# A change to a kernel

A Trainium2 kernel in raw Bass. Each change is traced through the code before it is run; then its result is given, and at the end why.

## The inputs

From the reference program:

~~~python
kernel_name = 'mk_xattn_ffn_d1_seqx_r4_bff9a6'
~~~

The reference program's inputs, by name, type and shape:

~~~text
x: float32 [8, 112, 256]
ctx_1024: float32 [8, 375, 256]
mask_Bx1xSxS2_ff0: float32 [8, 1, 112, 375]
L0_xattn_wo_w: float32 [256, 256]
L0_xattn_wo_b: float32 [256]
L0_ffn_gw: float32 [256, 32]
L0_ffn_gb: float32 [32]
L0_ffn_w1: float32 [32, 256, 128]
L0_ffn_b1: float32 [32, 128]
L0_ffn_w3: float32 [32, 256, 128]
L0_ffn_b3: float32 [32, 128]
L0_ffn_w2: float32 [32, 128, 256]
L0_ffn_b2: float32 [32, 256]
L0_ffn_sw1: float32 [256, 256]
L0_ffn_sb1: float32 [256]
L0_ffn_sw3: float32 [256, 256]
L0_ffn_sb3: float32 [256]
L0_ffn_sw2: float32 [256, 256]
L0_ffn_sb2: float32 [256]
~~~

## The kernel

This version passes the check below. Parts that the changes do not touch are left out, as marked.

~~~python
from contextlib import ExitStack
import concourse.bass as bass
from concourse import mybir
ALU = mybir.AluOpType
ACT = mybir.ActivationFunctionType
AX = mybir.AxisListType
F32 = mybir.dt.float32
F32R = mybir.dt.float32r
U32 = mybir.dt.uint32
I32 = mybir.dt.int32
P = 128
BANK = 512
HEADS = 16
TOPK = 4
KEEP_GROUPS = 4
GROUPS = 8
EPS = 1e-5
BIG = 3.0e38
def xattn_moe_kernel(nc, x, ctx, mask, wo_w, wo_b, gw, gb, w1, b1, w3, b3, w2, b2,
                     sw1, sb1, sw3, sb3, sw2, sb2, out):
    B, S, D = x.shape
    SK = ctx.shape[1]
    SKE = SK + SK % 2
    KT = 3
    KP = SK // KT
    DH = D // HEADS
    DK = D // P
    E, _, INTER = w1.shape
    VC = 32
    NSH = sw1.shape[1] // INTER
    NE = E + NSH
    GE = E // GROUPS
    T = B * S
    NCH = 2
    CB = B // NCH
    CT = CB * S
    assert KP * KT == SK and INTER == P and DK == 2 and DH == 16 and NSH == 2 and CT <= BANK and B % 2 == 0
    HPQ = 4
    QPB = HEADS // HPQ
    NQ = B * QPB
    RING = 2 * HPQ
    WARM = 6
    POOL_HEADS, DVE_HEADS, ACT_HEADS = (0, 1), (2,), (3,)
    def ring_units():
        units = [("k0", 0), ("q", 0), ("k1", 0)]
        for p in range(NQ + 1):
            if p:
                units += [("prob", HPQ * (p - 1) + j) for j in range(HPQ)]
            units += closing(p)
        return units + [("ctxT", B - 1)]
    def closing(p):
        b, r = p // QPB, p % QPB
        if p < NQ and r < 3 and b + 1 < B:
            return [(("k0", "k1", "q")[r], b + 1)]
        if p < NQ and r == 3 and b:
            return [("ctxT", b - 1)]
        return []
    UNIT = {u: n for n, u in enumerate(ring_units())}
    PART = P
    NBLK = -(-((TOPK * T + E * (PART - 1)) // PART) * PART // P)
    NWORD = -(-NBLK * P // (4 * PART))
    LIM = -(-T // PART)
    SHARES = (4, 2, 2, 2)
    STEP = 32
    N_ZERO = -(-NBLK // 4)
    DR = D + 8
    TAG = D + TOPK
    xs = nc.dram_tensor("expert_rows", (NBLK * P, DR), F32, kind="Internal").ap()
    ys = nc.dram_tensor("expert_out", (TOPK * T + NBLK * P, D), F32, kind="Internal").ap()
    with ExitStack() as st:
        def sb(name, shape, dt=F32):
            return st.enter_context(nc.sbuf_tensor(name, shape, dt))
        def sem(name):
            return st.enter_context(nc.semaphore(name))
        ps = st.enter_context(nc.psum_tensor("ps", [P, 8, BANK], F32))
        ident = sb("ident", [P, P])
# ... lines 77 to 93 left out
        xf = sb("xf", [P, DK, T])
        slot_i = sb("slot_i", [P, NBLK], I32)
        slot = sb("slot", [P, NBLK])
# ... lines 97 to 115 left out
        dve_step2 = sem("dve_step2")
# ... lines 117 to 145 left out
        S_BANK, T_BANK, SUM_BANK, AUX_BANK = 0, HPQ, HPQ + 2, HPQ + 3
        LOGITS = SUM_BANK
        def route(pe, b):
            for k in range(DK):
                ins = nc.tensor.matmul(ps[0:S, LOGITS, b * E:(b + 1) * E], xf[:, k, b * S:(b + 1) * S],
                                       gw_sb[:, k, :], start=(k == 0), stop=(k == DK - 1))
            return ins
        def attention(block, sba):
# ... lines 154 to 174 left out
            def _(sp):
                def load_context(b):
                    sp.dma_start(ctx_sb[:, b % 2], ctx[b].rearrange("(t p) d -> p t d", p=KP)).then_inc(ctx_in[b % 2], 16)
                def load_mask(b):
                    sp.dma_start(mask_sb[:, b % 2], mask[b, 0]).then_inc(mask_in[b % 2], 16)
# ... lines 180 to 189 left out
                sp.dma_start(wo_raw[:], wo_w.rearrange("(t p) d -> p t d", p=P)).then_inc(wo_in, 16)
                sp.dma_start(wob[:], wo_b.rearrange("(o d) -> o d", o=1).to_broadcast([S, D])).then_inc(const_in, 16)
                sp.dma_start(gw_sb[:], gw.rearrange("(t p) e -> p t e", p=P)).then_inc(const_in, 16)
                sp.dma_start(gb_sb[:], gb.rearrange("(o d) -> o d", o=1).to_broadcast([S, E])).then_inc(const_in, 16)
                sp.wait_ge(b2_zero, 1)
                sp.dma_start(b2a[0:E, :], b2).then_inc(const_in, 16)
                sp.dma_start(b2a[E:E + 1, :], sb2.rearrange("(o d) -> o d", o=1)).then_inc(const_in, 16)
                def load_shared():
                    for which, w in ((0, sw1), (1, sw3)):
                        for k in range(DK):
                            sp.dma_start(sw13[:, k, :, which * INTER:(which + 1) * INTER],
                                         w.rearrange("(k p) (t i) -> k p t i", p=P, i=INTER)[k]).then_inc(shared_in, 16)
                    sp.dma_start(sw2s[:], sw2.rearrange("(t p) d -> p t d", p=P)).then_inc(shared_in, 16)
                def load_weights(n):
                    if n < 2 * DK:
                        which, k = n // DK, n % DK
                        sp.dma_start(w13[:, k, :, which * INTER:(which + 1) * INTER],
                                     (w1, w3)[which].rearrange("e (k p) i -> k p e i", p=P)[k]).then_inc(weights_in, 16)
                    else:
                        half = slice((n - 2 * DK) * E // 2, (n - 2 * DK + 1) * E // 2)
                        sp.dma_start(w2s[:, half, :], w2[half].rearrange("e i d -> i e d")).then_inc(weights_in, 16)
                def clear_rows(n):
                    deep = min(4, NBLK - 4 * n)
                    sp.dma_start(xs[4 * n * P:(4 * n + deep) * P, 0:D].rearrange("(p r) d -> p r d", p=P),
                                 zero[:, 0:deep * D].rearrange("p (r d) -> p r d", d=D)).then_inc(xs_zero, 16)
# ... lines 215 to 228 left out
            def _(pool):
                pool.memset(ident[:], 0.0).then_inc(ident_zero, 1)
                pool.wait_ge(ident_zero, 1)
                pool.affine_select(out=ident[:], in_=ident[:], compare_op=ALU.not_equal, fill=1.0, base=0,
# ... lines 233 to 239 left out
                pool.wait_ge(places, 3)
                pool.tensor_copy(slot[:], slot_i[:]).then_inc(places, 1)
                pool.tensor_copy(normed[:, :, TAG], tag_i[:]).then_inc(tags_ok, 1)
                pool.wait_ge(places, 4)
                pool.wait_ge(empty_ok, 1)
                pool.tensor_copy(empty[:, :, 0], slot[:]).then_inc(empty_ok, 1)
                pool.tensor_scalar(empty[:, :, TOPK], slot[:], float(TOPK * T), None, ALU.add).then_inc(empty_ok, 1)
                pool.memset(vaug[:], 0.0).then_inc(values_zero, 1)
                pool.wait_ge(values_zero, 1)
                pool.memset(vaug[:, :, :, :, DH:DH + 1].rearrange("p a t h c -> p (a t h) c"), 1.0).then_inc(ones_ok, 1)
                pool.wait_ge(ones_ok, 1)
                def values(b):
                    pool.wait_ge(ctx_in[b % 2], 16 * (b // 2 + 1))
                    if b >= 2:
                        pool.wait_ge(valued, QPB * (b - 1))
                    pool.tensor_copy(vaug[:, b % 2, :, :, 0:DH],
                                     ctx_sb[:, b % 2].rearrange("p t (h c) -> p t h c", c=DH)).then_inc(values_ok, 1)
# ... lines 257 to 267 left out
            def _(pe):
                def warm(n, bank=SUM_BANK):
                    for _ in range(n):
                        nc.tensor.matmul(ps[:, bank, :].rearrange("p (r c) -> p r c", c=P), ident[:],
                                         ident[:].unsqueeze(1).to_broadcast([P, BANK // P, P]), start=True, stop=True)
                def bank_of(unit):
                    n = UNIT[unit]
                    if n >= 2:
                        pe.wait_ge(ring_read, n - 1)
                    return ps[:, T_BANK + n % 2, :]
                def turn_keys(b, t):
                    bank = bank_of((f"k{t}", b))
                    if t == 0:
                        pe.wait_ge(ctx_in[b % 2], 16 * (b // 2 + 1))
                    for c in range(KT):
                        ins = nc.tensor.transpose(bank[:, c * KP:(c + 1) * KP], ctx_sb[:, b % 2, c, t * P:(t + 1) * P],
                                                  ident[0:KP, 0:KP])
                    ins.then_inc(ring_full, 1)
                def turn_queries(b):
                    bank = bank_of(("q", b))
                    pe.wait_ge(q_ok, b + 1)
                    for t in range(DK):
                        ins = nc.tensor.transpose(bank[:, t * S:(t + 1) * S], normed[:, b, t * P:(t + 1) * P],
                                                  ident[0:S, 0:S])
                    ins.then_inc(ring_full, 1)
                def turn_att(b):
                    bank = bank_of(("ctxT", b))
                    pe.wait_ge(att_ok, 2 * b + 2)
                    for k in range(DK):
                        ins = nc.tensor.transpose(bank[:, k * S:(k + 1) * S], att[:, k * P:(k + 1) * P], ident[0:S, 0:S])
                    ins.then_inc(ring_full, 1)
# ... lines 299 to 311 left out
                def close(p):
                    for kind, b in closing(p):
                        if kind == "q":
                            turn_queries(b)
                        elif kind == "ctxT":
                            turn_att(b)
                        else:
                            turn_keys(b, int(kind[1]))
                def score(p):
                    b, g = p // QPB, p % QPB
                    if g == 0:
                        pe.wait_ge(ring_read, max(UNIT["q", b], UNIT["k0", b]) + 1)
                    if g == 2:
                        pe.wait_ge(ring_read, UNIT["k1", b] + 1)
                    if p:
                        pe.wait_ge(masked, HPQ * p)
                    for j in range(HPQ):
                        rows = slice(32 * j, 32 * j + 32)
                        nc.tensor.matmul(ps[0:S, S_BANK + j, 0:SK], qT[rows, b % 2, g // 2, g % 2, :],
                                         kT[rows, b % 2, g // 2, :], start=True, stop=True).then_inc(scores, 1)
                def value(p):
                    b, g = p // QPB, p % QPB
# ... lines 334 to 338 left out
                    for c in range(KT):
                        for j in range(HPQ):
                            h = 8 * (g // 2) + 2 * j + g % 2
                            ins = nc.tensor.matmul(ps[32 * j:32 * j + VC, SUM_BANK, g * S:(g + 1) * S],
                                                   vaug[:, b % 2, c, h, :],
                                                   pT[:, (HPQ * p + j) % RING, c * S:(c + 1) * S],
                                                   start=(c == 0), stop=(c == KT - 1))
                    ins.then_inc(valued, 1)
                def turn_sums(b):
                    pe.wait_ge(sums_ok, b + 1)
                    if b:
                        pe.wait_ge(prj_ok, b)
                    else:
                        pe.wait_ge(wo_copied, 1)
                    for g in range(QPB):
                        ins = nc.tensor.transpose(ps[0:S, AUX_BANK, g * P:(g + 1) * P], sums[:, g * S:(g + 1) * S], ident[:])
                    ins.then_inc(turned, 1)
                def project(b):
                    pe.wait_ge(ring_read, UNIT["ctxT", b] + 1)
                    pe.wait_ge(att_ok, 2 * b + 2)
                    for k in range(DK):
                        ins = nc.tensor.matmul(ps[0:S, AUX_BANK, 0:D], attT[:, k, :], woT[:, k, :],
                                               start=(k == 0), stop=(k == DK - 1))
                    ins.then_inc(projected, 1)
# ... lines 363 to 370 left out
                for p in range(NQ + 2):
# ... lines 372 to 375 left out
                    if p == 0:
                        pe.wait_ge(bias_in, 16 * 4)
                        nc.tensor.transpose(ps[:, AUX_BANK, 0:NE], b1r[:], ident[0:NE, 0:NE])
                        nc.tensor.transpose(ps[:, AUX_BANK, P:P + NE], b3r[:], ident[0:NE, 0:NE]).then_inc(bias_T, 1)
                    if p == 1:
                        pe.wait_ge(bias_copied, 2)
                        pe.wait_ge(wo_in, 16)
                        for t in range(DK):
                            for k in range(DK):
                                ins = nc.tensor.transpose(ps[:, AUX_BANK, (k * DK + t) * P:(k * DK + t + 1) * P],
                                                          wo_raw[:, t, k * P:(k + 1) * P], ident[:])
                        ins.then_inc(bias_T, 1)
                    if p % QPB == 0 and p >= 2 * QPB:
# ... lines 389 to 404 left out
                for c, own_batches in ((0, range(0, B // 2)), (1, range(B // 2, B - 1))):
                    pe.wait_ge(xn_ok, own_batches.stop)
                    for k in range(DK):
                        for b in own_batches:
                            at = (b - own_batches.start) * S
                            ins = nc.tensor.transpose(ps[:, 2 * c + k, at:at + S], normed[:, b, k * P:(k + 1) * P], ident[0:S, 0:S])
                        ins.then_inc(xT_full, 1)
                pe.wait_ge(sums_ok, B)
                for b in range(B - 1):
                    if b in (0, B // 2):
                        pe.wait_ge(xf_by_act, 2 if b == 0 else 4)
                    route(pe, b)
            @block.scalar
            def _(act):
                def copy_keys(b, t):
                    n = UNIT[f"k{t}", b]
                    act.wait_ge(ring_full, n + 1)
                    nc.scalar.copy(kT[:, b % 2, t, :], ps[:, T_BANK + n % 2, 0:SK]).then_inc(ring_read, 1)
                def copy_queries(b):
                    n = UNIT["q", b]
                    act.wait_ge(ring_full, n + 1)
                    if b == 0:
                        act.wait_ge(half_ok, 2)
                    for par in range(2):
                        ins = nc.scalar.activation(qT[:, b % 2, :, par, :],
                                                   ps[:, T_BANK + n % 2, 0:DK * S].rearrange("p (t s) -> p t s", t=DK),
                                                   ACT.Copy, scale=half[:, par:par + 1])
                    ins.then_inc(ring_read, 1)
                def copy_att(b):
                    n = UNIT["ctxT", b]
                    act.wait_ge(ring_full, n + 1)
                    nc.scalar.copy(attT[:].rearrange("p k s -> p (k s)"),
                                   ps[:, T_BANK + n % 2, 0:DK * S]).then_inc(ring_read, 1)
                def copy_sums(b):
                    act.wait_ge(valued, QPB * (b + 1))
                    nc.scalar.copy(sums[:], ps[:, SUM_BANK, 0:QPB * S]).then_inc(sums_ok, 1)
                def weigh(n):
                    at = UNIT["prob", n]
                    act.wait_ge(ring_full, at + 1)
                    nc.scalar.activation(pT[:, n % RING, :], ps[0:KP, T_BANK + at % 2, 0:KT * S],
                                         ACT.Exp).then_inc(ring_read, 1)
                def roots(lo, hi, turn):
                    act.wait_ge(var_ok, turn)
                    nc.scalar.activation(std[:, lo:hi], veps[:, lo:hi], ACT.Sqrt).then_inc(std_ok, 1)
                roots(0, 1, 1)
                def lower(p):
                    for j in ACT_HEADS:
                        n = HPQ * p + j
                        act.wait_ge(masked, n + 1)
                        nc.scalar.activation(z[:, n % RING, :], z[:, n % RING, :], ACT.Identity, scale=-1.0,
                                             bias=zmax[:, n % RING:n % RING + 1]).then_inc(by_act, 1)
# ... lines 456 to 459 left out
                for p in range(NQ + 1):
# ... lines 461 to 465 left out
                    for kind, b in closing(p):
                        if kind == "q":
                            copy_queries(b)
                        elif kind == "ctxT":
                            copy_att(b)
                        else:
                            copy_keys(b, int(kind[1]))
                    if p < NQ:
# ... lines 474 to 476 left out
                copy_att(B - 1)
                for n, (lo, hi, k) in enumerate(((0, B // 2, 0), (0, B // 2, 1), (B // 2, B - 1, 0), (B // 2, B - 1, 1))):
                    act.wait_ge(xT_full, n + 1)
                    nc.scalar.copy(xf[:, k, lo * S:hi * S], ps[:, n, 0:(hi - lo) * S]).then_inc(xf_by_act, 1)
                roots(B - 1, B, 4)
            @block.vector
            def _(dve):
                made = {"n": 0}
                def then_wait(ins):
                    made["n"] += 1
                    ins.then_inc(dve_step, 1)
                    dve.wait_ge(dve_step, made["n"])
                def variances(lo, hi):
                    for b in range(lo, hi):
                        ins = nc.vector.bn_aggr(mv[:, b, :], stats[:, b, :])
                    then_wait(ins)
                    nc.vector.tensor_scalar(veps[:, lo:hi], mv[:, lo:hi, 1], EPS, None, ALU.add).then_inc(var_ok, 1)
                def inverses(lo, hi, turn):
                    dve.wait_ge(std_ok, turn)
                    then_wait(nc.vector.reciprocal(rstd[:, lo:hi], std[:, lo:hi]))
                def normalise(b, src, done):
                    nc.vector.tensor_scalar(normed[:, b, 0:D], src[:, b, :], mv[:, b, 0:1], rstd[:, b:b + 1],
                                            ALU.subtract, ALU.mult).then_inc(done, 1)
                def mask_and_max(p):
                    b = p // QPB
                    if p % QPB == 0:
                        dve.wait_ge(mask_in[b % 2], 16 * (b // 2 + 1))
                    for j in range(HPQ):
                        n = HPQ * p + j
                        dve.wait_ge(scores, n + 1)
                        nc.vector.tensor_tensor_reduce(
                            out=z[:, n % RING, :], in0=ps[0:S, S_BANK + j, 0:SK], in1=mask_sb[:, b % 2, :],
                            scale=-1.0 if j in ACT_HEADS else 1.0, scalar=BIG if j in ACT_HEADS else -BIG,
                            op0=ALU.add, op1=ALU.min if j in ACT_HEADS else ALU.max,
                            accum_out=zmax[:, n % RING:n % RING + 1]).then_inc(masked, 1)
                def lower(p):
                    for j in DVE_HEADS:
                        n = HPQ * p + j
                        dve.wait_ge(masked, n + 1)
                        nc.vector.tensor_scalar(z[:, n % RING, :], z[:, n % RING, :], zmax[:, n % RING:n % RING + 1], None,
                                                ALU.subtract).then_inc(by_dve, 1)
                def divide(b):
                    dve.wait_ge(turned, b + 1)
                    then_wait(nc.vector.reciprocal(
                        rsum[:], ps[0:S, AUX_BANK, :].rearrange("s (h c) -> s h c", c=VC)[:, :, DH]))
                    for t in range(DK):
                        nc.vector.tensor_tensor(
                            att[:, t * P:(t + 1) * P].rearrange("s (j e c) -> s e j c", e=2, c=DH),
                            ps[0:S, AUX_BANK, 2 * t * P:2 * (t + 1) * P].rearrange("s (e j c) -> s e j c", e=2, c=VC)[:, :, :, 0:DH],
                            rsum[:, 8 * t:8 * t + 8].rearrange("s (e j) -> s e j", e=2).unsqueeze(3).to_broadcast([S, 2, 4, DH]),
                            ALU.mult).then_inc(att_ok, 1)
                def residual(b):
                    if b == 0:
                        dve.wait_ge(const_in, 16 * 5)
                    dve.wait_ge(projected, b + 1)
                    nc.vector.tensor_tensor(prj[:], ps[0:S, AUX_BANK, 0:D], wob[:], ALU.add).then_inc(prj_ok, 1)
                    dve.wait_ge(prj_ok, b + 1)
                    then_wait(nc.vector.scalar_tensor_tensor(x2[:, b, :], prj[:], 0.0, x_sb[:, b, :], ALU.max, ALU.add))
                    then_wait(nc.vector.bn_stats(stats[:, b, :], x2[:, b, :]))
                dve.wait_ge(ident_ok, 1)
                for par in range(2):
                    nc.vector.tensor_reduce(half[:, par:par + 1],
                                            ident[:].rearrange("p (j o c) -> p o j c", o=2, c=DH)[:, par], AX.XY,
                                            ALU.add).then_inc(half_ok, 1)
                dve.wait_ge(x0_in, 16)
# ... lines 542 to 576 left out
                inverses(B - 1, B, 4)
                normalise(B - 1, x2, xn_ok)
        gate_step = dve_step2
        scale_in = sem("scale_in")
        lmax_ok = sem("lmax_ok")
        probs_ok = sem("probs_ok")
        const_ok = sem("const_ok")
        ones_ok2 = sem("ones_ok2")
        h1_full = sem("h1_full")
        h3_full = sem("h3_full")
        silu_ok = sem("silu_ok")
        hs_ok = sem("hs_ok")
        sel_ok = sem("sel_ok")
        cw_ok = sem("cw_ok")
        ranked = sem("ranked")
        counted = sem("counted")
        cw_turned = sem("cw_turned")
        cwT_ok = sem("cwT_ok")
        shared_done = sem("shared_done")
        acc_ok = sem("acc_ok")
        slots_ok = sem("slots_ok")
        table_ok = sem("table_ok")
        scattered = [sem(f"scattered{r}") for r in range(TOPK)]
        xg_in = [sem(f"xg_in{q}") for q in range(4)]
        xg_turned = sem("xg_turned")
        xgT_ok = sem("xgT_ok")
        up_done = sem("up_done")
        biased = sem("biased")
        silued = sem("silued")
        h_ok = sem("h_ok")
        h_turned = sem("h_turned")
        hT_ok = sem("hT_ok")
        down_done = sem("down_done")
        y_ok = sem("y_ok")
        marks_in = sem("marks_in")
        to_ok = sem("to_ok")
        y_sent = [sem(f"y_sent{q}") for q in range(4)]
        rows_in = [[sem(f"rows_in{r}_{c}") for c in range(SHARES[r])] for r in range(TOPK)]
        summed = sem("summed")
        out_sent = sem("out_sent")
        def experts(block, sbe):
            b13 = sbe("b13", [P, E, 2 * INTER])
            ones = sbe("ones", [S, P], F32R)
            earlier = sbe("earlier", [S, S], F32R)
# ... lines 621 to 635 left out
            sel = sbe("sel", [S, B, E], F32R)
            best = sbe("best", [S, B, 8])
            above = sbe("above", [S, B, E])
            equal = sbe("equal", [S, B, E])
            n_above = sbe("n_above", [S, B])
            prefix = sbe("prefix", [S, B, E])
            restart = sbe("restart", [S, B, E])
            restart_g = sbe("restart_g", [S, B, GROUPS])
            cw = sbe("cw", [S, B, NE])
            count1 = sbe("count1", [P, 4 * NWORD])
            copies = sbe("copies", [P, TOPK])
            full = sbe("full", [P, LIM])
            over = sbe("over", [P, E, LIM])
            blocks = sbe("blocks", [P, E])
            ends = sbe("ends", [P, E])
            free = sbe("free", [P, 1])
            base1 = sbe("base1", [P, E])
            key = sbe("key", [S, B, E])
            mine = sbe("mine", [S, B, E])
            slots = sbe("slots", [S, B, TOPK], U32)
            gate = sbe("gate", [S, B, TOPK])
            owner = sbe("owner", [1, NWORD, 4])
            word = sbe("word", [1, NWORD])
            word_i = sbe("word_i", [1, NWORD], I32)
            places5 = sbe("places5", [1, 4])
            hs = sbe("hs", [P, NSH, T])
            marks = sbe("marks", [P, NBLK, DR - D])
            own_copy = sbe("own_copy", [P, NBLK, TOPK])
            copy_no = sbe("copy_no", [P, NBLK])
            to = sbe("to", [P, NBLK], U32)
            xg = sbe("xg", [P, 4, D])
            xgT = sbe("xgT", [P, 4, DK, P])
            hb = sbe("hb", [P, 2, 2 * INTER])
            sg = sbe("sg", [P, 2, INTER])
            hh = sbe("hh", [P, 2, INTER])
            y_sb = hs[:].rearrange("p t c -> p (t c)")[:, 0:4 * D].rearrange("p (q d) -> p q d", d=D)
            hT = hs[:].rearrange("p t c -> p (t c)")[:, 4 * D:4 * (D + P)].rearrange("p (q d) -> p q d", d=P)
            rows = b13[0:S]
            ones1 = above[:].rearrange("s b e -> s (b e)")[:, 0:P]
            earlier1 = above[:].rearrange("s b e -> s (b e)")[:, P:P + S]
            sil = xg[:].rearrange("p q d -> p (q d)")[:, 0:2 * CT].rearrange("p (u c) -> p u c", u=2)
            cwT = xgT[0:NE].rearrange("p q k s -> p (q k s)")[:, 0:T]
            def owner_of(words, n):
                return (words[n // 4] >> (5 * (n % 4))) & (E - 1)
            MARKS_AT, TO_AT = 6, 5
            def next_rows(j):
                if j < TOPK - 2:
                    return range(j + 1, j + 2)
                if j == TOPK - 2:
                    return range(j + 1, j + 3)
                return range(j + 2, min(j + 3, NBLK))
            T_BANKS, U_BANKS, H_BANK, Y_BANKS = (4, 5), (6, 7), 0, (2, 3)
            @block.sync
            def _(sp):
                sp.dma_start(b13[:, :, 0:INTER], b1.rearrange("(o e) i -> o e i", o=1).to_broadcast([P, E, INTER])).then_inc(scale_in, 16)
                sp.dma_start(b13[:, :, INTER:2 * INTER], b3.rearrange("(o e) i -> o e i", o=1).to_broadcast([P, E, INTER])).then_inc(scale_in, 16)
                def load(j):
                    if j >= 4:
                        sp.wait_ge(xg_turned, j - 3)
                    sp.dma_start(xg[:, j % 4, :], xs[P * j:P * (j + 1), 0:D]).then_inc(xg_in[j % 4], 16)
                sp.wait_ge(hs_ok, 2 * NSH)
                for j in range(NBLK):
                    if j < TOPK:
                        sp.wait_ge(scattered[TOPK - 1 - j], 16 * B)
                    load(j)
                    if j == MARKS_AT:
                        sp.dma_start(marks[:], xs.rearrange("(j p) d -> p j d", p=P)[:, :, D:DR]).then_inc(marks_in, 16)
# ... lines 703 to 715 left out
            def _(pool):
                pool.memset(restart[:], 1.0).then_inc(const_ok, 1)
                pool.memset(restart_g[:], 1.0).then_inc(const_ok, 1)
                pool.memset(cw[:], 1.0).then_inc(const_ok, 1)
                pool.memset(ones1[:], 1.0).then_inc(ones_ok2, 1)
                pool.wait_ge(const_ok, 3)
# ... lines 722 to 731 left out
                for r in reversed(range(TOPK)):
                    for b in range(B):
                        pool.indirect_dma_start(xs, bass.IndirectOffsetOnAxis(ap=slots[:, b, r:r + 1], axis=0),
                                                normed[:, b, :], None).then_inc(scattered[r], 16)
                pool.wait_ge(to_ok, 1)
                for j in range(NBLK):
                    pool.wait_ge(y_ok, j + 1)
                    pool.indirect_dma_start(ys, bass.IndirectOffsetOnAxis(ap=to[:, j:j + 1], axis=0),
                                            y_sb[:, j % 4, :], None).then_inc(y_sent[j % 4], 16)
            @block.tensor
            def _(pe):
                b = B - 1
                pe.wait_ge(xn_ok, B)
                for k in range(DK):
                    ins = nc.tensor.transpose(ps[:, 5, k * S:(k + 1) * S], normed[:, b, k * P:(k + 1) * P], ident[0:S, 0:S])
                ins.then_inc(xT_full, 1)
                pe.wait_ge(xf_by_act, 5)
                route(pe, b).then_inc(logits_ok, 1)
                def shared_up(u):
                    t, c = u // NCH, u % NCH
                    for which, full_, read in ((0, h1_full, silu_ok), (1, h3_full, hs_ok)):
                        if u >= 2:
                            pe.wait_ge(read, u - 1)
                        for k in range(DK):
                            ins = nc.tensor.matmul(ps[:, 2 * (u % 2) + which, 0:CT],
                                                   sw13[:, k, t, which * INTER:(which + 1) * INTER],
                                                   xf[:, k, c * CT:(c + 1) * CT], start=(k == 0), stop=(k == DK - 1))
                        ins.then_inc(full_, 1)
                pe.wait_ge(shared_in, 16 * 5)
# ... lines 761 to 763 left out
                pe.wait_ge(ones_ok2, 4)
                nc.tensor.matmul(ps[0:S, 5, 0:B * E], earlier[:], sel[:].rearrange("s b e -> s (b e)"), start=True, stop=True)
                for b in range(B - 1):
                    ins = nc.tensor.matmul(ps[0:S, 5, (b + 1) * E:B * E].rearrange("s (b e) -> s b e", e=E), ones[:, 0:S],
                                           sel[:, b:b + 1, :].to_broadcast([S, B - 1 - b, E]), start=False,
                                           stop=True, skip_group_check=True)
                ins.then_inc(ranked, 1)
                for b in range(B):
                    ins = nc.tensor.matmul(ps[:, 6, 0:E], ones[:], sel[:, b, :], start=(b == 0), stop=(b == B - 1))
                ins.then_inc(counted, 1)
                for u in range(2, 2 * NSH):
                    shared_up(u)
                pe.wait_ge(cw_ok, 1)
                for b in range(B):
                    ins = nc.tensor.transpose(ps[0:NE, (4, 7)[b // CB], (b % CB) * S:(b % CB + 1) * S], cw[:, b, :], ident[0:S, 0:S])
                    if b % CB == CB - 1:
                        ins.then_inc(cw_turned, 1)
                pe.wait_ge(hs_ok, 2 * NSH)
                for b in range(B):
                    zb = ps[0:S, b // 2, (b % 2) * D:(b % 2 + 1) * D]
                    toks = slice(b * S, (b + 1) * S)
                    for t in range(NSH):
                        nc.tensor.matmul(zb, hs[:, t, toks], sw2s[:, t, :], start=(t == 0), stop=False)
                    if b % CB == 0:
                        pe.wait_ge(cwT_ok, b // CB + 1)
                    nc.tensor.matmul(zb, cwT[:, toks], b2a[:], start=False, stop=True).then_inc(shared_done, 1)
                def turn_rows(j):
                    pe.wait_ge(xg_in[j % 4], 16 * (j // 4 + 1))
                    if j >= 2:
                        pe.wait_ge(xgT_ok, j - 1)
                    for k in range(DK):
                        ins = nc.tensor.transpose(ps[:, T_BANKS[j % 2], k * P:(k + 1) * P], xg[:, j % 4, k * P:(k + 1) * P], ident[:])
                    ins.then_inc(xg_turned, 1)
                def up(j):
                    pe.wait_ge(xgT_ok, j + 1)
                    if j >= 2:
                        pe.wait_ge(biased, j - 1)
                    for k in range(DK):
                        ins = nc.tensor.matmul(ps[:, U_BANKS[j % 2], 0:2 * INTER], xgT[:, j % 4, k, :],
                                               w13[:, k, bass.ds(owner_of(words, j), 1), :].rearrange("p o c -> p (o c)"),
                                               start=(k == 0), stop=(k == DK - 1))
                    ins.then_inc(up_done, 1)
                def turn_h(j):
                    pe.wait_ge(h_ok, j + 1)
                    if j >= 2:
                        pe.wait_ge(hT_ok, j - 1)
                    nc.tensor.transpose(ps[:, H_BANK + j % 2, 0:P], hh[:, j % 2, :], ident[:]).then_inc(h_turned, 1)
                def down(j):
                    pe.wait_ge(hT_ok, j + 1)
                    if j >= 2:
                        pe.wait_ge(y_ok, j - 1)
                    nc.tensor.matmul(ps[:, Y_BANKS[j % 2], 0:D], hT[:, j % 4, :],
                                     w2s[:, bass.ds(owner_of(words, j), 1), :].rearrange("p o c -> p (o c)"),
                                     start=True, stop=True).then_inc(down_done, 1)
                pe.wait_ge(table_ok, 1)
                words = [pe.value_load(word_i[0:1, n:n + 1], min_val=0, max_val=E ** 4 - 1) for n in range(NWORD)]
                pe.wait_ge(acc_ok, B)
                pe.wait_ge(cwT_ok, NCH)
# ... lines 822 to 835 left out
            def _(act):
                act.wait_ge(xT_full, 5)
                nc.scalar.copy(xf[:, :, (B - 1) * S:B * S], ps[:, 5, 0:DK * S].rearrange("p (k s) -> p k s", k=DK)).then_inc(xf_by_act, 1)
                act.wait_ge(lmax_ok, 1)
                nc.scalar.activation(ex[:], lg[:], ACT.Exp).then_inc(probs_ok, 1)
# ... lines 841 to 849 left out
                def copy_rows(j):
                    act.wait_ge(xg_turned, j + 1)
                    nc.scalar.copy(xgT[:, j % 4].rearrange("p k s -> p (k s)"), ps[:, T_BANKS[j % 2], 0:D]).then_inc(xgT_ok, 1)
                def silu(j):
                    act.wait_ge(biased, j + 1)
                    nc.scalar.activation(sg[:, j % 2, :], hb[:, j % 2, 0:INTER], ACT.Silu).then_inc(silued, 1)
# ... lines 856 to 864 left out
                    if TOPK - 1 <= j < NBLK:
                        silu(j)
            @block.vector
            def _(dve):
                steps = {"n": 0}
                def chained(ins):
                    steps["n"] += 1
                    ins.then_inc(gate_step, 1)
                    dve.wait_ge(gate_step, steps["n"])
                TT = nc.vector.tensor_tensor
                def over_e(ap, shape):
                    return ap.unsqueeze(2).to_broadcast(shape)
                def shared_h(u):
                    t, c = u // NCH, u % NCH
                    dve.wait_ge(h3_full, u + 1)
                    dve.wait_ge(silu_ok, u + 1)
                    nc.vector.scalar_tensor_tensor(hs[:, t, c * CT:(c + 1) * CT], ps[:, 2 * (u % 2) + 1, 0:CT], b3T[:, t:t + 1],
                                                   sil[:, u % 2, :], ALU.add, ALU.mult).then_inc(hs_ok, 1)
                for f in range(4):
                    nc.vector.memset(places5[:, f:f + 1], float(E ** f))
                chained(nc.vector.memset(over[:, 0:4 * NWORD // LIM + 1, :], 1.0))
                unit = over[:].rearrange("p e l -> p (e l)")[:, 0:4 * NWORD]
                chained(nc.vector.tensor_tensor_scan(count1[:], unit, unit, 0.0, ALU.mult, ALU.add))
                chained(nc.vector.tensor_scalar(copies[:], count1[:, 0:TOPK], -1.0, float(T), ALU.add, ALU.mult))
                chained(nc.vector.tensor_scalar(full[:], count1[:, 0:LIM], -1.0, float(PART), ALU.add, ALU.mult))
                dve.wait_ge(logits_ok, 1)
                chained(TT(lg[:], ps[0:S, LOGITS, 0:B * E].rearrange("s (b e) -> s b e", e=E),
                           gb_sb[:].unsqueeze(1).to_broadcast([S, B, E]), ALU.add))
                chained(nc.vector.tensor_reduce(lmax[:], lg[:], AX.X, ALU.max))
                TT(lg[:], lg[:], over_e(lmax[:], [S, B, E]), ALU.subtract).then_inc(lmax_ok, 1)
                dve.wait_ge(probs_ok, 1)
                chained(nc.vector.tensor_reduce(esum[:], ex[:], AX.X, ALU.add))
                chained(nc.vector.reciprocal(lmax[:], esum[:]))
                chained(TT(sc[:], ex[:], over_e(lmax[:], [S, B, E]), ALU.mult))
                four = sc[:].rearrange("s b (g f) -> s (b g) f", f=GE)
                TT(pmax[:], four[:, :, 0:2], four[:, :, 2:4], ALU.max)
                chained(TT(pmin[:], four[:, :, 0:2], four[:, :, 2:4], ALU.min))
                TT(top1[:], pmax[:, :, 0], pmax[:, :, 1], ALU.max)
                TT(lowm[:], pmax[:, :, 0], pmax[:, :, 1], ALU.min)
                chained(TT(highm[:], pmin[:, :, 0], pmin[:, :, 1], ALU.max))
                chained(TT(top2[:], lowm[:], highm[:], ALU.max))
                chained(TT(gs[:].rearrange("s b g -> s (b g)"), top1[:], top2[:], ALU.add))
                def choose(chosen, values, width, count, starts):
                    for b in range(B):
                        ins = nc.vector.max(best[:, b, :], values[:, b, :])
                    chained(ins)
                    lim = best[:, :, count - 1:count].to_broadcast([S, B, width])
                    ab, eq, pf = above[:, :, 0:width], equal[:, :, 0:width], prefix
                    if width != E:
                        ab = above[:].rearrange("s b e -> s (b e)")[:, 0:B * width].rearrange("s (b w) -> s b w", w=width)
                        eq = equal[:].rearrange("s b e -> s (b e)")[:, 0:B * width].rearrange("s (b w) -> s b w", w=width)
                    pf = prefix[:].rearrange("s b e -> s (b e)")[:, 0:B * width]
                    TT(ab, values, lim, ALU.is_gt)
                    chained(TT(eq, values, lim, ALU.is_equal))
                    nc.vector.tensor_reduce(n_above[:], ab, AX.X, ALU.add)
                    chained(nc.vector.tensor_tensor_scan(pf, starts[:].rearrange("s b w -> s (b w)"),
                                                         eq.rearrange("s b w -> s (b w)"), 0.0, ALU.mult, ALU.add))
                    pf3 = pf.rearrange("s (b w) -> s b w", w=width)
                    chained(TT(pf3, pf3, over_e(n_above[:], [S, B, width]), ALU.add))
                    chained(nc.vector.scalar_tensor_tensor(eq, pf3, float(count), eq, ALU.is_le, ALU.mult))
                    chosen_by = TT(chosen, ab, eq, ALU.add)
                    return chosen_by
                dve.wait_ge(const_ok, 5)
                dve.wait_ge(ones_ok2, 4)
                chained(choose(keep[:], gs[:], GROUPS, KEEP_GROUPS, restart_g))
                chained(nc.vector.tensor_scalar(keepm[:], keep[:], -1.0, None, ALU.add))
                k4 = keep[:].rearrange("s b g -> s (b g)").unsqueeze(2).to_broadcast([S, B * GROUPS, GE])
                km4 = keepm[:].rearrange("s b g -> s (b g)").unsqueeze(2).to_broadcast([S, B * GROUPS, GE])
                m4 = msc[:].rearrange("s b (g f) -> s (b g) f", f=GE)
                chained(TT(m4, four, k4, ALU.mult))
                chained(TT(m4, m4, km4, ALU.add))
                choose(sel[:], msc[:], E, TOPK, restart).then_inc(sel_ok, 1)
                dve.wait_ge(sel_ok, 1)
                TT(cw[:, :, 0:E], sc[:], sel[:].bitcast(F32), ALU.mult).then_inc(cw_ok, 1)
                shared_h(0)
                shared_h(1)
                dve.wait_ge(counted, 1)
                chained(TT(over[:], ps[:, 6, 0:E].unsqueeze(2).to_broadcast([P, E, LIM]),
                           full[:].unsqueeze(1).to_broadcast([P, E, LIM]), ALU.is_gt))
                chained(nc.vector.tensor_reduce(blocks[:], over[:], AX.X, ALU.add))
                chained(nc.vector.memset(base1[:], 1.0))
                chained(nc.vector.tensor_tensor_scan(ends[:], base1[:], blocks[:], 0.0, ALU.mult, ALU.add))
                chained(nc.vector.tensor_scalar(free[:], ends[:, E - 1:E], -1.0, float(NBLK), ALU.mult, ALU.add))
                chained(nc.vector.tensor_scalar(ends[:], ends[:], free[:], None, ALU.add))
                chained(TT(blocks[:], ends[:], blocks[:], ALU.subtract))
                chained(nc.vector.tensor_scalar(base1[:], blocks[:], float(PART), 1.0, ALU.mult, ALU.add))
                chained(TT(key[:], ps[0:S, 5, 0:B * E].rearrange("s (b e) -> s b e", e=E),
                           base1[0:S].unsqueeze(1).to_broadcast([S, B, E]), ALU.add))
                chained(TT(key[:], key[:], sel[:].bitcast(F32), ALU.mult))
                for b in range(B):
                    ins = nc.vector.max(best[:, b, :], key[:, b, :])
                chained(ins)
                nc.vector.tensor_scalar(slots[:], best[:, :, 0:TOPK], -1.0, None, ALU.add).then_inc(slots_ok, 1)
                nc.vector.tensor_scalar(normed[:, :, D:D + TOPK], best[:, :, 0:TOPK], -1.0, None, ALU.add).then_inc(slots_ok, 1)
                shared_h(2)
                shared_h(3)
                for lo in range(0, 4 * NWORD, STEP):
                    some = slice(lo, min(lo + STEP, 4 * NWORD))
                    n = some.stop - lo
                    passed = xf[0:1].rearrange("p k c -> p (k c)")[:, 0:n * E].rearrange("p (j e) -> p j e", e=E)
                    chained(TT(passed, ends[0:1].unsqueeze(1).to_broadcast([1, n, E]),
                               count1[0:1, some].unsqueeze(2).to_broadcast([1, n, E]), ALU.is_lt))
                    chained(nc.vector.tensor_reduce(owner[:].rearrange("p n f -> p (n f)")[:, some], passed, AX.X, ALU.add))
                chained(nc.vector.scalar_tensor_tensor(owner[:], owner[:], float(E - 1),
                                                       places5[:].unsqueeze(1).to_broadcast([1, NWORD, 4]), ALU.min, ALU.mult))
                chained(nc.vector.tensor_reduce(word[:], owner[:], AX.X, ALU.add))
                nc.vector.tensor_copy(word_i[:], word[:]).then_inc(table_ok, 1)
                for r in range(TOPK):
                    chained(TT(mine[:], key[:], best[:, :, r:r + 1].to_broadcast([S, B, E]), ALU.is_equal))
                    chained(TT(mine[:], mine[:], cw[:, :, 0:E], ALU.mult))
                    chained(nc.vector.tensor_reduce(gate[:, :, r], mine[:], AX.X, ALU.add))
                for b in range(B):
                    dve.wait_ge(shared_done, 2 * (b // 2) + 2)
                    TT(x2[:, b, :], ps[0:S, b // 2, (b % 2) * D:(b % 2 + 1) * D], x2[:, b, :], ALU.add).then_inc(acc_ok, 1)
                def copy_y(j):
                    dve.wait_ge(down_done, j + 1)
                    if j >= 4:
                        dve.wait_ge(y_sent[j % 4], 16 * (j // 4))
                    nc.vector.tensor_copy(y_sb[:, j % 4, :], ps[:, Y_BANKS[j % 2], 0:D]).then_inc(y_ok, 1)
                dve.wait_ge(table_ok, 1)
                words = [dve.value_load(word_i[0:1, n:n + 1], min_val=0, max_val=E ** 4 - 1) for n in range(NWORD)]
                def results_go():
                    dve.wait_ge(marks_in, 16)
                    chained(TT(own_copy[:], marks[:, :, 0:TOPK], over_e(slot[:], [P, NBLK, TOPK]), ALU.is_equal))
                    chained(TT(own_copy[:], own_copy[:], copies[:].unsqueeze(1).to_broadcast([P, NBLK, TOPK]), ALU.mult))
                    chained(nc.vector.tensor_reduce(copy_no[:], own_copy[:], AX.X, ALU.add))
                    TT(to[:], copy_no[:], marks[:, :, TOPK], ALU.add).then_inc(to_ok, 1)
                dve.wait_ge(scale_in, 16 * 2)
                for j in range(NBLK + 3):
                    if j == TO_AT:
                        results_go()
                    if j < NBLK:
                        dve.wait_ge(up_done, j + 1)
                        TT(hb[:, j % 2, :], ps[:, U_BANKS[j % 2], 0:2 * INTER],
                           b13[:, bass.ds(owner_of(words, j), 1), :].rearrange("p o c -> p (o c)"), ALU.add).then_inc(biased, 1)
                    if j >= 3:
                        copy_y(j - 3)
                    if j < NBLK:
                        dve.wait_ge(silued, j + 1)
                        TT(hh[:, j % 2, :], hb[:, j % 2, INTER:2 * INTER], sg[:, j % 2, :], ALU.mult).then_inc(h_ok, 1)
                dve.wait_ge(acc_ok, B)
                for n, r in enumerate(reversed(range(TOPK))):
                    for b in range(B):
                        dve.wait_ge(rows_in[r][b * SHARES[r] // B], 16)
                        if n:
                            dve.wait_ge(summed, (n - 1) * B + b + 1)
                        nc.vector.scalar_tensor_tensor(x2[:, b, :], rows[:, r * B + b, :], gate[:, b, r:r + 1],
                                                       x2[:, b, :], ALU.mult, ALU.add).then_inc(summed, 1)
        with ExitStack() as own_tiles:
            attention(own_tiles.enter_context(nc.Block()), lambda n, s, d=F32: own_tiles.enter_context(nc.sbuf_tensor(n, s, d)))
        with ExitStack() as own_tiles:
            experts(own_tiles.enter_context(nc.Block()), lambda n, s, d=F32: own_tiles.enter_context(nc.sbuf_tensor(n, s, d)))
_INS = ["x", "ctx_1024", "mask_Bx1xSxS2_ff0", "L0_xattn_wo_w", "L0_xattn_wo_b", "L0_ffn_gw", "L0_ffn_gb",
        "L0_ffn_w1", "L0_ffn_b1", "L0_ffn_w3", "L0_ffn_b3", "L0_ffn_w2", "L0_ffn_b2", "L0_ffn_sw1",
        "L0_ffn_sb1", "L0_ffn_sw3", "L0_ffn_sb3", "L0_ffn_sw2", "L0_ffn_sb2"]
def kernel(**inputs):
    import numpy as _np
    import concourse.bacc as _bacc
    from concourse import mybir as _mybir
    from concourse.bass_utils import run_bass_kernel_spmd as _run
    nc = _bacc.Bacc("TRN2", target_bir_lowering=False, num_devices=1)
    arrays, args = {}, []
    for name in _INS:
        a = _np.ascontiguousarray(inputs[name])
        arrays[f"in_{name}"] = a
        args.append(nc.dram_tensor(f"in_{name}", a.shape, _mybir.dt.from_np(a.dtype), kind="ExternalInput").ap())
    shape = inputs["x"].shape
    args.append(nc.dram_tensor("out_x", shape, _mybir.dt.float32, kind="ExternalOutput").ap())
# ... lines 1033 to 1036 left out
~~~

## The check

Each version is built for the chip and then run in the instruction-level simulator with its race detector on. The run must end, and the outputs must be finite and agree with the reference within bounds. A version can fail by a data race, a semaphore race, a deadlock, NaN or inf, wrong values, a read of memory that it has not written, or a refusal by the build. The simulator fills memory that was never written with NaN and refuses most reads of bytes that still belong to an earlier tile.

## Change 1, to the kernel above

~~~diff
--- before.py
+++ after.py
@@ -595,7 +595,10 @@
         shared_done = sem("shared_done")
         acc_ok = sem("acc_ok")
         slots_ok = sem("slots_ok")
+        owner_ok = sem("owner_ok")
+        words_full = sem("words_full")
         table_ok = sem("table_ok")
+        gates_ok = sem("gates_ok")
         scattered = [sem(f"scattered{r}") for r in range(TOPK)]
         xg_in = [sem(f"xg_in{q}") for q in range(4)]
         xg_turned = sem("xg_turned")
@@ -654,10 +657,11 @@
             mine = sbe("mine", [S, B, E])
             slots = sbe("slots", [S, B, TOPK], U32)
             gate = sbe("gate", [S, B, TOPK])
-            owner = sbe("owner", [1, NWORD, 4])
-            word = sbe("word", [1, NWORD])
+            passed = sbe("passed", [4 * NWORD, E])
+            owner = sbe("owner", [4 * NWORD, 1])
+            pack = sbe("pack", [4 * NWORD, NWORD])
             word_i = sbe("word_i", [1, NWORD], I32)
-            places5 = sbe("places5", [1, 4])
+            places5 = sbe("places5", [P, 4])
             hs = sbe("hs", [P, NSH, T])
             marks = sbe("marks", [P, NBLK, DR - D])
             own_copy = sbe("own_copy", [P, NBLK, TOPK])
@@ -678,6 +682,7 @@
             def owner_of(words, n):
                 return (words[n // 4] >> (5 * (n % 4))) & (E - 1)
             MARKS_AT, TO_AT = 6, 5
+            GATES_AT = 10
             def next_rows(j):
                 if j < TOPK - 2:
                     return range(j + 1, j + 2)
@@ -782,6 +787,9 @@
                 for b in range(B):
                     zb = ps[0:S, b // 2, (b % 2) * D:(b % 2 + 1) * D]
                     toks = slice(b * S, (b + 1) * S)
+                    if b == 1:
+                        pe.wait_ge(owner_ok, 1)
+                        nc.tensor.matmul(ps[0:1, 6, P:P + NWORD], owner[:], pack[:], start=True, stop=True).then_inc(words_full, 1)
                     for t in range(NSH):
                         nc.tensor.matmul(zb, hs[:, t, toks], sw2s[:, t, :], start=(t == 0), stop=False)
                     if b % CB == 0:
@@ -883,6 +891,10 @@
                 for f in range(4):
                     nc.vector.memset(places5[:, f:f + 1], float(E ** f))
                 chained(nc.vector.memset(over[:, 0:4 * NWORD // LIM + 1, :], 1.0))
+                apart = above[:].rearrange("s b e -> s (b e)")[0:4 * NWORD, P + S - 4 * NWORD:P + S].rearrange("p (n f) -> p n f", f=4)
+                chained(TT(apart, ident[0:4 * NWORD, 0:4 * NWORD].rearrange("p (n f) -> p n f", f=4),
+                           places5[0:4 * NWORD].unsqueeze(1).to_broadcast([4 * NWORD, NWORD, 4]), ALU.mult))
+                chained(nc.vector.tensor_reduce(pack[:], apart, AX.X, ALU.add))
                 unit = over[:].rearrange("p e l -> p (e l)")[:, 0:4 * NWORD]
                 chained(nc.vector.tensor_tensor_scan(count1[:], unit, unit, 0.0, ALU.mult, ALU.add))
                 chained(nc.vector.tensor_scalar(copies[:], count1[:, 0:TOPK], -1.0, float(T), ALU.add, ALU.mult))
@@ -956,23 +968,15 @@
                 chained(ins)
                 nc.vector.tensor_scalar(slots[:], best[:, :, 0:TOPK], -1.0, None, ALU.add).then_inc(slots_ok, 1)
                 nc.vector.tensor_scalar(normed[:, :, D:D + TOPK], best[:, :, 0:TOPK], -1.0, None, ALU.add).then_inc(slots_ok, 1)
+                chained(nc.vector.tensor_scalar(passed[:], ends[0:4 * NWORD], slot[0:4 * NWORD, 0:1], None, ALU.is_le))
+                chained(nc.vector.tensor_reduce(owner[:], passed[:], AX.X, ALU.add))
+                nc.vector.tensor_scalar(owner[:], owner[:], float(E - 1), None, ALU.min).then_inc(owner_ok, 1)
                 shared_h(2)
                 shared_h(3)
-                for lo in range(0, 4 * NWORD, STEP):
-                    some = slice(lo, min(lo + STEP, 4 * NWORD))
-                    n = some.stop - lo
-                    passed = xf[0:1].rearrange("p k c -> p (k c)")[:, 0:n * E].rearrange("p (j e) -> p j e", e=E)
-                    chained(TT(passed, ends[0:1].unsqueeze(1).to_broadcast([1, n, E]),
-                               count1[0:1, some].unsqueeze(2).to_broadcast([1, n, E]), ALU.is_lt))
-                    chained(nc.vector.tensor_reduce(owner[:].rearrange("p n f -> p (n f)")[:, some], passed, AX.X, ALU.add))
-                chained(nc.vector.scalar_tensor_tensor(owner[:], owner[:], float(E - 1),
-                                                       places5[:].unsqueeze(1).to_broadcast([1, NWORD, 4]), ALU.min, ALU.mult))
-                chained(nc.vector.tensor_reduce(word[:], owner[:], AX.X, ALU.add))
-                nc.vector.tensor_copy(word_i[:], word[:]).then_inc(table_ok, 1)
-                for r in range(TOPK):
-                    chained(TT(mine[:], key[:], best[:, :, r:r + 1].to_broadcast([S, B, E]), ALU.is_equal))
-                    chained(TT(mine[:], mine[:], cw[:, :, 0:E], ALU.mult))
-                    chained(nc.vector.tensor_reduce(gate[:, :, r], mine[:], AX.X, ALU.add))
+                dve.wait_ge(words_full, 1)
+                nc.vector.tensor_copy(word_i[:], ps[0:1, 6, P:P + NWORD]).then_inc(table_ok, 1)
+                dve.wait_ge(table_ok, 1)
+                words = [dve.value_load(word_i[0:1, n:n + 1], min_val=0, max_val=E ** 4 - 1) for n in range(NWORD)]
                 for b in range(B):
                     dve.wait_ge(shared_done, 2 * (b // 2) + 2)
                     TT(x2[:, b, :], ps[0:S, b // 2, (b % 2) * D:(b % 2 + 1) * D], x2[:, b, :], ALU.add).then_inc(acc_ok, 1)
@@ -981,8 +985,14 @@
                     if j >= 4:
                         dve.wait_ge(y_sent[j % 4], 16 * (j // 4))
                     nc.vector.tensor_copy(y_sb[:, j % 4, :], ps[:, Y_BANKS[j % 2], 0:D]).then_inc(y_ok, 1)
-                dve.wait_ge(table_ok, 1)
-                words = [dve.value_load(word_i[0:1, n:n + 1], min_val=0, max_val=E ** 4 - 1) for n in range(NWORD)]
+                def weigh_copies(n):
+                    r = n // 3
+                    if n % 3 == 0:
+                        chained(TT(mine[:], key[:], best[:, :, r:r + 1].to_broadcast([S, B, E]), ALU.is_equal))
+                    elif n % 3 == 1:
+                        chained(TT(mine[:], mine[:], cw[:, :, 0:E], ALU.mult))
+                    else:
+                        nc.vector.tensor_reduce(gate[:, :, r], mine[:], AX.X, ALU.add).then_inc(gates_ok, 1)
                 def results_go():
                     dve.wait_ge(marks_in, 16)
                     chained(TT(own_copy[:], marks[:, :, 0:TOPK], over_e(slot[:], [P, NBLK, TOPK]), ALU.is_equal))
@@ -993,6 +1003,8 @@
                 for j in range(NBLK + 3):
                     if j == TO_AT:
                         results_go()
+                    if GATES_AT <= j < GATES_AT + 3 * TOPK:
+                        weigh_copies(j - GATES_AT)
                     if j < NBLK:
                         dve.wait_ge(up_done, j + 1)
                         TT(hb[:, j % 2, :], ps[:, U_BANKS[j % 2], 0:2 * INTER],
@@ -1003,6 +1015,7 @@
                         dve.wait_ge(silued, j + 1)
                         TT(hh[:, j % 2, :], hb[:, j % 2, INTER:2 * INTER], sg[:, j % 2, :], ALU.mult).then_inc(h_ok, 1)
                 dve.wait_ge(acc_ok, B)
+                dve.wait_ge(gates_ok, TOPK)
                 for n, r in enumerate(reversed(range(TOPK))):
                     for b in range(B):
                         dve.wait_ge(rows_in[r][b * SHARES[r] // B], 16)
~~~

### Trace

1. The hunks, in order:
   - Semaphores `owner_ok`, `words_full` and `gates_ok` are added.
   - Tiles: `passed` [4*NWORD, E] and `pack` [4*NWORD, NWORD] are new, `owner` becomes [4*NWORD, 1], `places5` becomes [P, 4], and `word` goes.
   - `GATES_AT = 10`.
   - PE, at b == 1: a matmul of `owner` and `pack` into bank 6, columns P..P+NWORD.
   - DVE prologue: `apart`, a view of `above`, is written and then reduced into `pack`.
   - DVE after `slots_ok`: `passed` and `owner` are computed. The serial table goes, `word_i` comes from PSUM, and the `value_load`s move up.
   - The gate computation becomes `weigh_copies`, spread over the expert loop.
   - One wait on `gates_ok` before the final sum.

2. Sizes. `rows = b13[0:S]` is indexed by `r * B + b`, so 4B <= E. `>> (5 * ...)` with `& (E - 1)` gives E = 32, hence B <= 8. `above` flattened has 32B columns and must hold P+S. `hs` must hold 4*(D+P) = 1536 columns from 2T, so T >= 768. With B = 8, S lies in 96..128. For S = 128: NBLK = ceil(8160/128) = 64, NWORD = 16, 4*NWORD = 64. For S = 96: NBLK = 56, NWORD = 14, 4*NWORD = 56. All new tiles have at most 128 partitions. Growth per partition is a few hundred bytes.

3. Table arithmetic. The old test was `ends < count1`, with count1[n] = n+1, for block n. The new one is `ends[0:4*NWORD]` <= `slot[...,0:1]`. `slot` is compared against marks of rows laid out "(j p)", so its column 0 on partition p should be p; its iota line is left out. With integers, ends <= n equals ends < n+1. `ends` is equal on every partition, because `counted` comes from an all-ones stationary operand of P columns. The clamp to 31 stays. The table is unchanged.

4. `pack`. `ident[0:64, 0:64]` viewed (n f), times `places5[f]` = 32^f, summed over f, leaves 32^(p%4) at column p//4 of row p. The matmul `owner[:]` (K=64, M=1) by `pack[:]` (N=16) gives word n as the sum of owner[4n+f]*32^f, below 2^20. Both operands are F32 in SBUF with start partition 0, and the output is F32 in PSUM. `places5` is written by four memsets, followed by a chained memset on the same queue before the read. VectorE is a strict FIFO, and the wait on the later instruction covers the earlier ones.

5. Does the bank 6 matmul spoil `counted` or a partial sum? DVE reads `ps[:, 6, 0:E]` in a chained op well before `owner_ok` is incremented, and the PE waits `owner_ok, 1`. `start=True` clears only bits in bank 6, while `zb` for b = 0..7 uses banks 0..3. The b = 0 group closed with `stop=True` before this point. DVE then reads after `words_full`, and `up(1)`, next in bank 6, comes after `pe.wait_ge(acc_ok, B)`. Nothing collides.

6. Is there a cycle? PE at b == 1 needs `owner_ok`. DVE increments it after `counted`, which precedes it in PE order, and before `shared_h(2)`. PE already waited `hs_ok, 2 * NSH` = 4, so DVE has passed `owner_ok` by then. DVE waits `words_full` = 1, which the PE issues with only b = 0 in front; that needs `cwT_ok` 1, whose ScalarE line is left out but which depends on `cw_turned` from earlier PE work. DVE waits on nothing from `acc_ok` there. No cycle appears in the printed lines.

7. Gates. j runs 0..66 for NBLK = 64; n = 0..11 at j = 10..21, so r = 0..3 with three steps each. j = 10: `is_equal` into `mine`, chained. j = 11: times `cw`, chained. j = 12: reduce into `gate[:, :, 0]`, `gates_ok` = 1. j = 13 writes `mine` again, behind the reduce that reads it and behind DVE's wait on `silued` at j = 12, which ScalarE raises after waiting for the `biased` add that DVE issues after that reduce. j = 21 makes `gates_ok` = 4, and the tail waits `gates_ok, TOPK` before `gate` is read. `key`, `best` and `cw` have no later printed writer. This closes with the new wait.

8. Words. `table_ok` is still incremented once, by the copy of PSUM to `word_i`. PE and DVE both wait for 1 before `value_load`. The removed scratch in `xf[0:1]` takes no wait with it that another engine used.

9. `apart` is `above` flattened, partitions 0..4*NWORD-1, columns P+S-4*NWORD..P+S-1. For S = 128 that is columns 192..255; for S = 96 with 56 blocks, columns 168..223. Who else holds these bytes? `ones1` takes columns 0..P-1, clear of both. `earlier1 = above[...][:, P:P + S]` takes columns 128..255 or 128..223 on S partitions. `apart` lies wholly inside `earlier1` in both cases.

10. Who uses `earlier1`, and when? It stages `earlier`, the F32R operand the PE reads after `pe.wait_ge(ones_ok2, 4)`. GpSimd issues `pool.memset(ones1[:], 1.0).then_inc(ones_ok2, 1)`; the remaining increments up to 4, and the uses of `earlier1`, are in left-out lines (722-731, or conceivably the ScalarE ones). The vector block is printed in this part and names `earlier1` nowhere, so its writer and its reader sit on another engine. DVE touched `above` before the change only inside `choose`, behind `dve.wait_ge(ones_ok2, 4)`.

11. Does anything order the new DVE write against them? It stands behind four `memset`s of `places5` and one of `over`, with only `gate_step` waits on DVE's own increments. The first cross-engine wait is `dve.wait_ge(logits_ok, 1)`, later in the queue, and `ones_ok2` is waited for later still. So nothing makes DVE wait for the staging. In the other direction, the staging engine would have to wait for the `apart` reduction. The diff adds no wait there, and the only increments DVE makes before this point are on `gate_step`; a wait on that counter in the unchanged lines would have had no purpose before. The engines run independently and synchronise only through semaphores, as the Trainium skill's architecture overview states.

12. Consequence. Both engines start the block together. GpSimd's write of the triangle into `earlier1` can land between DVE's product and its reduce into `pack`, or DVE's product can land before `earlier1` is copied into `earlier`. The first gives a wrong word table, the second wrong ranks. Even when the timing is kind, the two accesses overlap on partitions 0..63 with no ordering, which a race detector reports on any schedule.

13. Weighing. Table arithmetic, the PSUM bank, gates and waits close. The fault is the scratch view `apart` laid over `earlier1` ahead of `dve.wait_ge(ones_ok2, 4)`. Its other side rests on left-out lines, but a named staging view with its own completion count leaves little room for another reading. It is met at the start of the expert block, before any wrong value could reach an output. The forecast is a data race in SBUF between VectorE and the engine that builds `earlier`.

Verdict before the run: it fails with a data race (chance of passing: 8 in 100).

### Result

The version failed with a data race.

~~~text
RaceCondition: Single-core race (core 0)
WRITE(above) without proper synchronization with prior op READ(above) which is DVE instruction #396, but this WRITE is only synchronized with DVE instructions through #389.
Prior Instruction I-5743 : DVE TensorReduce wait:S[dve_step2]>=2 out=[dt.float32@pack_set:[[15, 60], [1, 15]]] in=[dt.float32@above_set+180:[[256, 60], [4, 15], [1, 4]]] op=AluOpType.add axis=AxisListType.X  update:S[dve_step2]++1
Current Instruction I-2946 :  PL TensorScalarAffineSelect wait:S[ones_ok2]>=1 out=[dt.float32@above_set+128:[[256, 112], [1, 112]]] in=[R[Pool_zero], dt.float32@above_set:[[256, 112], [1, 112]]] base=0 pattern=[[1, 112]] channel_multiplier=-1 compare_op=AluOpType.is_gt fill_value=nan  update:S[ones_ok2]++1
~~~

## Trying a fix

Steps 9 to 12 found it. DVE's reduce I-5743 reads `above` at +180 on 60 partitions, inside `earlier1`; GpSimd's I-2946 writes 112 columns at +128 behind only `ones_ok2` >= 1. `apart` needs scratch no other engine touches: the tail of `over`, clear of `unit`.

~~~diff
--- before.py
+++ after.py
@@ -892,5 +892,5 @@
                     nc.vector.memset(places5[:, f:f + 1], float(E ** f))
                 chained(nc.vector.memset(over[:, 0:4 * NWORD // LIM + 1, :], 1.0))
-                apart = above[:].rearrange("s b e -> s (b e)")[0:4 * NWORD, P + S - 4 * NWORD:P + S].rearrange("p (n f) -> p n f", f=4)
+                apart = over[0:4 * NWORD].rearrange("p e l -> p (e l)")[:, E * LIM - 4 * NWORD:E * LIM].rearrange("p (n f) -> p n f", f=4)
                 chained(TT(apart, ident[0:4 * NWORD, 0:4 * NWORD].rearrange("p (n f) -> p n f", f=4),
                            places5[0:4 * NWORD].unsqueeze(1).to_broadcast([4 * NWORD, NWORD, 4]), ALU.mult))
~~~

With S = 112, `over` has 32 * 7 = 224 columns. Its memset fills 0..62, `unit` reads 0..59, and `apart` takes 164..223. All printed users of `over` are on DVE, and its next full write follows the chained reduce. No semaphore count or space total changes. The remaining risk is a second fault in the moved table, its bank 6 matmul or the spread gates that this early race hid; the printed waits appear to close those. Chance of passing: 88 in 100.

The patched version passed the check.

The run confirms that moving `apart` to columns 164 to 223 of `over` ends the race and that the outputs still agree with the reference; the patched version was not run on a chip. This cures the fault: the overlap is gone, and no wait is added. It gives up no part of the change and no overlap between engines. `mine`, whose printed accesses are all on DVE, should have served too.

## Why change 1 failed

The deciding rule is that engines run independently and only semaphores order them, as the message shows and the Trainium skill's architecture overview states. Before the change, DVE touched `above` only in `choose`, behind `dve.wait_ge(ones_ok2, 4)`.

A chip could be harmed. Pool's write may land between the product and the reduce and spoil `pack`, or the product may overwrite the finished triangle before it is used and spoil the ranks. Which happens, if either, was not run.

The trace in hindsight. The forecast of a data race was right. Steps 9 to 11 decided it.

Step 2 says "Growth per partition is a few hundred bytes". With NWORD = 15, `passed` adds 128 and `pack` 60, while `owner` drops 236 and `word` 60, a net fall of 108.

Step 2 takes `NBLK` as a ceiling, 64 for S = 128 and 56 for S = 96. The printed line divides by `PART` inside the inner minus, which rounds down, so they are 63 and 55; `NWORD` stays 16 and 14. Steps 7 and 9 carry the same slip: for S = 128, j runs 0..65, and S = 96 has 55 blocks with 56 table entries. With the S = 112 of the run, `NBLK` is 59 and j runs 0..61.

Step 4 takes K = 64 and N = 16 for the matmul; in the run they are 60 and 15.

Step 5 says "`up(1)`, next in bank 6"; `U_BANKS` is (6, 7), so `up(0)` uses bank 6. It too stands behind `pe.wait_ge(acc_ok, B)`.

Step 12 says "partitions 0..63"; the message shows 60 partitions, 0 to 59.

Steps 10 and 12 rested on left-out lines for the writer and for the copy into `earlier`. The message settles the writer as Pool, closing the ScalarE doubt; the copy remains unseen.

To carry over. When a change borrows part of an existing tile as early scratch, list every named view of that tile, such as `earlier1`, and check that a semaphore orders the new accesses with the other engine's writes and reads of it. A wait that stands later in the queue does not cover the borrowed use.
